# A change to a kernel

A Trainium2 kernel in raw Bass. Each change is traced through the code before it is run; then its result is given, and at the end why.

## The inputs

From the reference program:

~~~python
kernel_name = 'mk_conv_preact_d2_conv_nchw512_r2_ba38c7'
~~~

The reference program's inputs, by name, type and shape:

~~~text
x: float32 [4, 256, 32, 32]
L0_conv_ln_w: float32 [256]
L0_conv_ln_b: float32 [256]
L0_conv_q_w: float32 [256, 256]
L0_conv_k_w: float32 [256, 256]
L0_conv_v_w: float32 [256, 256]
L0_conv_o_w: float32 [256, 256]
L0_conv_W1: float32 [8, 32, 32]
L0_conv_b1: float32 [8, 1, 32]
L0_conv_ttt_ln_w: float32 [8, 32]
L0_conv_ttt_ln_b: float32 [8, 32]
L0_conv_lr_w: float32 [8, 1, 256]
L0_conv_lr_b: float32 [8, 1, 1]
L0_conv_tok_idx_delta: float32 [16]
L0_conv_post_w: float32 [256]
L0_conv_post_b: float32 [256]
L1_conv_W: float32 [256, 281]
L1_conv_bias: float32 [256]
~~~

## The kernel

This version passes the check below. Parts that the changes do not touch are left out, as marked.

~~~python
from contextlib import ExitStack
import numpy as np
import concourse.bass as bass
from concourse import mybir
F32 = mybir.dt.float32
ALU = mybir.AluOpType
ACT = mybir.ActivationFunctionType
AX = mybir.AxisListType
ds = bass.ds
P = 128
B, C, H, W_ = 4, 256, 32, 32
N = H * W_
NT = B * N
J = C // P
NH, HD, CS = 8, 32, 16
NC = N // CS
E = 2
BLK = 512
NBLK = NT // BLK
PER = N // BLK
GROUP = 8
KS = 5
S = KS * KS
PAD = KS // 2
RB = 4
NRB = H // RB
XW = W_ + 2 * PAD
EPS_GN, EPS_LN, EPS_IN, EPS_NORM = 1e-5, 1e-5, 1e-6, 1e-6
CONST = dict(ident=P, mean_c=P, mean_g=P, chunk_ones=P, emask=E, emask_k=E, causal=E * CS, inv_t=CS,
             shift_on=7, shift_off=7, spread=8 * E * HD)
PARAM = dict(ln_w=J, ln_b=J, post_w=J, post_b=J, conv_b=J, g=E, bb=E, g_row=HD, b1_row=HD,
             delta=CS, lr_b=1, w1=J * HD)
def columns(widths):
    at, out = 0, {}
    for name, w in widths.items():
        out[name] = (at, w)
        at += w
    return out, at
CONST_AT, NCONST = columns(CONST)
PARAM_AT, NPARAM = columns(PARAM)
def build(nc, x, out, wq, wk, wv, wo, wlr, wx, ws, params, consts, rope):
    ctx = ExitStack()
    with ctx:
        def sb(name, shape):
            return ctx.enter_context(nc.sbuf_tensor(name, shape, F32))
        def sem(name):
            return ctx.enter_context(nc.semaphore(name))
        X = sb("X", [P, J, NT])
        KP = sb("KP", [P, J, NT])
        QP = sb("QP", [P, J, NT])
        TK = sb("TK", [P, J, 2, NT])
        TT, KN = TK[:, :, 0, :], TK[:, :, 1, :]
        par = sb("par", [P, NPARAM])
        small = sb("small", [P, 512])
        lrh = sb("lrh", [P, NC, B])
        wsm = sb("wsm", [P, J, C])
        work = sb("work", [P, 7712])
        def pcol(name, i=0, n=1, rows=P):
            at = PARAM_AT[name][0] + i
            return par[0:rows, at:at + n]
        used = [0]
        def scol(n):
            used[0] += n
            assert used[0] <= 512
            return small[:, used[0] - n:used[0]]
# ... lines 66 to 69 left out
        amask = scol(E * CS)
        upd_mask = scol(E)
        w0 = scol(J * HD)
        b0 = scol(HD)
        stat = scol(J * B * 2 * 6)
        mv = scol(J * B * 2)
        gm = scol(J * B * 2)
        gdev = scol(J * B)
        tok = scol(CS)
        one = scol(1)
        sqrt_warm = scol(1)
        counts = []
        def value(eng, v):
            if isinstance(v, int):
                return v
            r = eng.alloc_register(f"count{len(counts)}")
            counts.append(r)
            eng.reg_mov(r, v)
            return eng.snap(r, min_val=1, max_val=1 << 12)
        class Carve:
            def __init__(self):
                self.at = 0
            def __call__(self, *dims):
                n = int(np.prod(dims))
                v = work[:, self.at:self.at + n]
                self.at += n
                assert self.at <= work.shape[1], self.at
                if len(dims) == 1:
                    return v
                names = "abcdef"[:len(dims)]
                return v.rearrange(f"p ({' '.join(names)}) -> p {' '.join(names)}",
                                   **dict(zip(names, dims)))
        PS = ctx.enter_context(nc.psum_tensor("PS", [P, 8, BLK], F32))
        cst = sb("cst", [P, NCONST])
        ones_blk = sb("ones_blk", [P, P])
        mask2 = sb("mask2", [P, B * 2 * E * CS])
        pick = sb("pick", [P, 4, P])
        def ccol(name, i=0, n=None, rows=P):
            at, w = CONST_AT[name]
            n = w - i if n is None else n
            return cst[0:rows, at + i:at + i + n]
        ident, mean_c, mean_g = ccol("ident"), ccol("mean_c"), ccol("mean_g")
        def group_norm(block, src, tag, extra_vector=None, extra_loads=None, have_stats=False):
            s_bn, s_mv, s_g1, s_gc, s_dev, s_g2, s_var, s_sd, s_r, s_a = (
                sem(f"{tag}_{n}") for n in ("bn", "mv", "g1", "gc", "dev", "g2", "var", "sd", "r", "a"))
            s_in = [sem(f"{tag}_in{b}") for b in range(B)]
            s_par = sem(f"{tag}_par")
            st = stat.rearrange("p (b h j s) -> p b h j s", b=B, h=PER, s=6)
            @block.sync
            def _(sp):
                if extra_loads:
                    extra_loads(sp, s_in, s_par)
            @block.vector
            def _(dve):
                for b in range(0 if have_stats else B):
                    for j in range(J):
                        if extra_loads:
                            dve.wait_ge(s_in[b], 16)
                        for h in range(PER):
                            nc.vector.bn_stats(
                                st[:, b, h, j, :],
                                src[:, j, b * N + h * BLK:b * N + (h + 1) * BLK]).then_inc(s_bn, 1)
                    if b == 0 and extra_vector:
                        extra_vector(dve, s_par)
                if not have_stats:
                    dve.wait_ge(s_bn, B * J * PER)
                for k in range(B * J):
                    nc.vector.bn_aggr(mv[:, 2 * k:2 * k + 2], st[:, k // J, :, k % J, :]).then_inc(s_mv, 1)
                dve.wait_ge(s_g1, 1)
                nc.vector.tensor_copy(gm, PS[:, 0, 0:2 * B * J]).then_inc(s_gc, 1)
                dve.wait_ge(s_gc, 1)
                dve.wait_ge(s_mv, B * J)
                m2 = mv.rearrange("p (k t) -> p k t", t=2)
                g2 = gm.rearrange("p (k t) -> p k t", t=2)
                nc.vector.tensor_tensor(gdev, m2[:, :, 0], g2[:, :, 0], ALU.subtract).then_inc(s_dev, 1)
                dve.wait_ge(s_dev, 1)
                nc.vector.tensor_tensor(gdev, gdev, gdev, ALU.mult).then_inc(s_dev, 1)
                dve.wait_ge(s_g2, 1)
                nc.vector.tensor_tensor(gdev, PS[:, 1, 0:B * J], g2[:, :, 1], ALU.add).then_inc(s_var, 1)
                dve.wait_ge(s_sd, 1)
                nc.vector.reciprocal(gn_a, gn_a).then_inc(s_r, 1)
                dve.wait_ge(s_r, 1)
                nc.vector.scalar_tensor_tensor(gn_c, g2[:, :, 0], -1.0, gn_a, ALU.mult, ALU.mult
                                               ).then_inc(s_a, 1)
            @block.tensor
            def _(pe):
                if extra_loads:
                    pe.wait_ge(s_par, 32)
                pe.wait_ge(s_mv, B * J)
                nc.tensor.matmul(PS[:, 0, 0:2 * B * J], mean_g, mv, start=True, stop=True).then_inc(s_g1, 1)
                pe.wait_ge(s_dev, 2)
                nc.tensor.matmul(PS[:, 1, 0:B * J], mean_g, gdev, start=True, stop=True).then_inc(s_g2, 1)
            @block.scalar
            def _(act):
                if extra_loads:
                    act.wait_ge(s_k0, 3)
                    nc.scalar.activation(sqrt_warm, eps5, ACT.Sqrt)
                act.wait_ge(s_var, 1)
                nc.scalar.activation(gn_a, gdev, ACT.Sqrt, bias=eps5).then_inc(s_sd, 1)
# ... lines 169 to 171 left out
        sq = carve(J, BLK)
        sd = carve(P)
        kc, ksw = carve(2, BLK), carve(2, BLK)
        wkv = carve(J, 2 * C)
        wl = carve(J, HD)
        sum_x, sum_sq = carve(BLK), carve(BLK)
        wvw = wsm
        lrt = sb("lrt", [P, 8 * B * NH])
        s_k0 = sem("s_k0")
        s_pick = sem("pick_rows")
        s_wl0 = sem("wl_zero")
        s_w, s_rt, s_sp2 = sem("s_w"), sem("ropetab"), sem("spread_table")
        FIRST = CONST_AT["spread"][0]
# ... lines 185 to 198 left out
        with nc.Block() as block:
# ... lines 200 to 202 left out
                def link(ins):
                    n[0] += 1
                    ins.then_inc(s_d, 1)
                    dve.wait_ge(s_d, n[0])
                dve.wait_ge(s_par, 32)
                nc.vector.tensor_scalar(neg_g, pcol("g", 0, E), -1.0, None, ALU.mult).then_inc(s_d, 1)
                nc.vector.tensor_tensor(bbg, pcol("bb", 0, E), pcol("g", 0, E), ALU.mult).then_inc(s_d, 1)
                nc.vector.tensor_tensor(g2row, pcol("g_row", 0, HD), pcol("g_row", 0, HD), ALU.mult
                                        ).then_inc(s_d, 1)
                n[0] = 3
                link(nc.vector.tensor_tensor(tok, ccol("inv_t"), pcol("delta", 0, CS), ALU.add))
                link(nc.vector.tensor_scalar(tok, tok, 0.0, None, ALU.max))
                link(nc.vector.tensor_tensor(
                    amask.rearrange("p (e t) -> p e t", e=E),
                    ccol("causal").rearrange("p (e t) -> p e t", e=E),
                    tok.unsqueeze(1).broadcast_to([P, E, CS]), ALU.mult))
                link(nc.vector.tensor_scalar(amask, amask, -1.0, None, ALU.mult))
                link(nc.vector.tensor_scalar(upd_mask, ccol("emask"), tok[:, CS - 1:CS], -1.0,
                                             ALU.mult, ALU.mult))
                link(nc.vector.tensor_scalar(ones_blk[:, :], ccol("chunk_ones"), tok[:, CS - 1:CS], -1.0,
                                             ALU.mult, ALU.mult))
                w1 = pcol("w1", 0, J * HD).rearrange("p (j d) -> p j d", d=HD)
                link(nc.vector.tensor_reduce(gdev[:, 0:J], w1, AX.X, ALU.add))
                link(nc.vector.tensor_reduce(gdev[:, J:J + 1], pcol("b1_row", 0, HD), AX.X, ALU.add))
                link(nc.vector.scalar_tensor_tensor(
                    w0.rearrange("p (j d) -> p j d", d=HD),
                    gdev[:, 0:J].unsqueeze(2).broadcast_to([P, J, HD]), -1.0 / HD, w1, ALU.mult, ALU.add))
                link(nc.vector.scalar_tensor_tensor(
                    b0, gdev[:, J:J + 1].broadcast_to([P, HD]), -1.0 / HD, pcol("b1_row", 0, HD),
                    ALU.mult, ALU.add))
            @block.gpsimd
            def _(pool):
                pool.memset(eps5, EPS_GN).then_inc(s_k0, 1)
                pool.memset(eps6, EPS_IN).then_inc(s_k0, 1)
                pool.memset(one, 1.0).then_inc(s_k0, 1)
                pool.memset(wl, 0.0).then_inc(s_wl0, 1)
                pool.memset(pick[:, :, :], 0.0).then_inc(s_pick, 1)
                pool.wait_ge(s_pick, 1)
                for g in range(4):
                    pool.memset(pick[HD * g:HD * g + 1, g, :], 1.0).then_inc(s_pick, 1)
            group_norm(block, X, "gn1", derive, first_loads)
        swap = [(i + HD // 2) % HD for i in range(HD)]
        def blk_of(t, i):
            return t[:, ds(i * BLK, BLK)]
        def has(i, n):
            return not isinstance(i, int) or i + n < NBLK
        def layer_norm(tag, src, sq, sd, eps, w, b, scale, spread_bank, ready=None, sums=None, at=None):
            q = {n: sem(f"{tag}_{n}") for n in ("in", "mean", "xc", "sq", "var", "sd", "rs", "wide", "xh", "xn", "add",
                                               "addsq")}
            def tile(i, j):
                return src[:, j, ds((i if at is None else at[i]) * BLK, BLK)]
            def act_a(act, i):
                for j in range(J):
                    scale(act, i, j).then_inc(q["in"], 1)
            def pool_sum(pool, i, first):
                mean, there = value(pool, i + 0), value(pool, i * J + J)
                pool.wait_ge(s_k0, 2)
                pool.wait_ge(q["in"], there)
                if not first:
                    pool.wait_ge(q["mean"], mean)
                nc.gpsimd.tensor_tensor(sums[0], tile(i, 0), tile(i, 1), ALU.add).then_inc(q["add"], 1)
            def pool_sum_squares(pool, i, first):
                var, there = value(pool, i + 0), value(pool, i * J + J)
                pool.wait_ge(s_k0, 2)
                pool.wait_ge(q["sq"], there)
                if not first:
                    pool.wait_ge(q["var"], var)
                nc.gpsimd.tensor_tensor(sums[1], sq[:, 0, :], sq[:, 1, :], ALU.add).then_inc(q["addsq"], 1)
            def pe_mean(pe, i, first):
                if not first:
                    pe.wait_ge(q["xc"], i * J)
                if sums:
                    pe.wait_ge(q["add"], i + 1)
                    nc.tensor.matmul(PS[:, 0, :], mean_c, sums[0], start=True, stop=True
                                     ).then_inc(q["mean"], 1)
                    return
                pe.wait_ge(ready or q["in"], i * J + J)
                for j in range(J):
                    m = nc.tensor.matmul(PS[:, 0, :], mean_c, tile(i, j), start=(j == 0), stop=(j == J - 1))
                m.then_inc(q["mean"], 1)
            def dve_center(dve, i):
                dve.wait_ge(q["mean"], i + 1)
                for j in range(J):
                    nc.vector.tensor_tensor(tile(i, j), tile(i, j), PS[:, 0, :], ALU.subtract
                                            ).then_inc(q["xc"], 1)
            def act_square(act, i, first):
                if not first:
                    act.wait_ge(q["addsq" if sums else "var"], i + 0)
                for j in range(J):
                    act.wait_ge(s_k0, 2)
                    act.wait_ge(q["xc"], i * J + j + 1)
                    nc.scalar.activation(sq[:, j, :], tile(i, j), ACT.Square).then_inc(q["sq"], 1)
            def pe_var(pe, i, first):
                if not first:
                    pe.wait_ge(q["xh"], i * J)
                if sums:
                    pe.wait_ge(q["addsq"], i + 1)
                else:
                    pe.wait_ge(q["sq"], i * J + J)
                parts = (sums[1],) if sums else (sq[:, 0, :], sq[:, 1, :])
                for k, v in enumerate(parts):
                    for g in range(4):
                        m = nc.tensor.matmul(PS[HD * g:HD * g + HD, 1, 0:P], mean_c[:, 0:HD],
                                             v[:, g * P:(g + 1) * P], start=(k == 0),
                                             stop=(k == len(parts) - 1), skip_group_check=True)
                m.then_inc(q["var"], 1)
            def act_sd(act, i, first):
                act.wait_ge(q["var"], i + 1)
                if not first:
                    act.wait_ge(q["wide"], i + 0)
                nc.scalar.activation(sd, PS[:, 1, 0:P], ACT.Sqrt, bias=eps).then_inc(q["sd"], 1)
            def dve_invert(dve, i):
                dve.wait_ge(q["sd"], i + 1)
                nc.vector.reciprocal(sd, sd).then_inc(q["rs"], 1)
            def pe_widen(pe, i, first):
                if first:
                    pe.wait_ge(s_pick, 5)
                pe.wait_ge(q["rs"], i + 1)
                if not first:
                    pe.wait_ge(q["xh"], i * J)
                for g in range(4):
                    m = nc.tensor.matmul(PS[:, spread_bank, g * P:(g + 1) * P], pick[:, g, :], sd,
                                         start=True, stop=True, skip_group_check=True)
                m.then_inc(q["wide"], 1)
            def dve_scale(dve, i):
                dve.wait_ge(q["wide"], i + 1)
                for j in range(J):
                    nc.vector.tensor_tensor(tile(i, j), tile(i, j), PS[:, spread_bank, :], ALU.mult
                                            ).then_inc(q["xh"], 1)
            def act_affine(act, i):
                for j in range(J):
                    act.wait_ge(s_k0, 2)
                    act.wait_ge(q["xh"], i * J + j + 1)
                    nc.scalar.activation(tile(i, j), tile(i, j), ACT.Identity, scale=pcol(w, j),
                                         bias=pcol(b, j)).then_inc(q["xn"], 1)
            return q, tile, act_a, pe_mean, dve_center, act_square, pe_var, act_sd, dve_invert, pe_widen, dve_scale, \
                act_affine, pool_sum, pool_sum_squares
        ga8 = sb("ga8", [P, 2, J, NBLK])
        def spread_gn(dve, s):
            for k, src in enumerate((gn_a, gn_c)):
                for j in range(J):
                    nc.vector.tensor_copy(
                        ga8[:, k, j, :].rearrange("p (b h) -> p b h", h=PER),
                        src.rearrange("p (b j) -> p b j", j=J)[:, :, j].unsqueeze(2).broadcast_to([P, B, PER])
                    ).then_inc(s, 1)
        s_sp, s_qperm = sem("gn_spread"), sem("qperm")
        with nc.Block() as block:
            q1, xt, act_a, pe_mean, dve_center, act_square, pe_var, act_sd, dve_invert, pe_widen, dve_scale, \
                act_affine, pool_sum, pool_sum_squares = \
                layer_norm("ln1", X, sq, sd, eps5, "ln_w", "ln_b",
                           lambda act, i, j: nc.scalar.activation(
                               X[:, j, ds(i * BLK, BLK)], X[:, j, ds(i * BLK, BLK)], ACT.Identity,
                               scale=ga8[:, 0, j, ds(i, 1)], bias=ga8[:, 1, j, ds(i, 1)]),
                           1, sums=(sum_x, sum_sq))
            s_proj, s_kc, s_ksw, s_ksin, s_rope, s_tt, s_lr, s_kperm, s_ttf, s_tr, s_sig, s_spread, s_lrh = (
                sem(n) for n in ("proj", "kc", "ksw", "ksin", "rope", "tt", "lr", "kperm", "ttf", "lr_tr", "sig",
                                 "lr_spread", "lr_h"))
            NPJ = 7
            def rate_rows(i):
                if isinstance(i, int) and i == 0:
                    return lrt[:, 0:P]
                return X[:, 0, ds((i - 1) * BLK, P)]
            @block.sync
            def _(sp):
                def permute(i, first):
                    if not first:
                        sp.wait_ge(s_kperm, i * 128)
                    sp.wait_ge(s_rope, i * 2 * J + J)
                    for k in range(J):
                        for a2 in range(2):
                            for e in range(E):
                                a = 2 * k + a2
                                r = 2 * HD * a2 + HD * e
                                sp.dma_start(KN[HD * a:HD * a + HD, e, ds(i * BLK, BLK)],
                                             KP[r:r + HD, k, ds(i * BLK, BLK)]).then_inc(s_kperm, 16)
# ... lines 378 to 381 left out
                sp.wait_ge(s_sp2, 16)
            @block.tensor
            def _(pe):
                pe.wait_ge(s_w, 64)
                def proj(i, m, first):
                    if m < 2 * J:
                        lhs = lambda j: wkv[:, j, m * P:(m + 1) * P]
                    else:
                        lhs = lambda j: wvw[:, j, (m - 2 * J) * P:(m - 2 * J + 1) * P]
                    if not first:
                        if m < 2 * J:
                            pe.wait_ge(s_ksw, (i - 1) * (2 * J) + m + 1)
                        else:
                            pe.wait_ge(s_tt, (i - 1) * J + m - 2 * J + 1)
                        if m == 0:
                            pe.wait_ge(s_lr, i + 0)
                    for j in range(J):
                        mm = nc.tensor.matmul(PS[:, 2 + m, :], lhs(j), xt(i, j), start=(j == 0), stop=(j == J - 1))
                    mm.then_inc(s_proj, 1)
                def rates(i):
                    pe.wait_ge(s_ksw, value(pe, i * (2 * J) + 1))
                    for j in range(J):
                        for g in range(4):
                            mm = nc.tensor.matmul(PS[HD * g:HD * g + HD, 2, 0:P], wl[:, j, :],
                                                  xt(i, j)[:, g * P:(g + 1) * P], start=(j == 0),
                                                  stop=(j == J - 1), skip_group_check=True)
                    mm.then_inc(s_proj, 1)
                def body(i, first):
# ... lines 410 to 428 left out
                pe.wait_ge(s_lr, NBLK)
                pe.wait_ge(q1["xh"], NBLK * J)
                for i in range(NBLK):
                    tr = nc.tensor.transpose(PS[:, 1 + i // 4, (i % 4) * P:(i % 4 + 1) * P], rate_rows(i), ident)
                tr.then_inc(s_tr, 1)
                pe.wait_ge(s_sig, 2)
                pe.wait_ge(s_sp2, 16)
                pe.wait_ge(q1["xc"], NBLK * J)
                for n in range(8):
                    for e in range(E):
                        for a in range(4):
                            mm = nc.tensor.matmul(
                                PS[HD * a:HD * a + HD, 0, n * 8 * B:(n + 1) * 8 * B],
                                ccol("spread", (n * E + e) * HD, HD),
# ... lines 443 to 447 left out
                def rope_in(i, m, first):
                    t = m % 2
                    dve.wait_ge(s_proj, i * NPJ + m + 1)
                    if not (first and m < 2):
                        dve.wait_ge(s_rope, i * (2 * J) + m - 1)
                    h = ds((i % PER) * BLK, BLK)
                    nc.vector.tensor_tensor(kc[:, t, :], PS[:, 2 + m, :], cosT[:, h], ALU.mult).then_inc(s_kc, 1)
                    nc.vector.stream_shuffle(ksw[:, t, :], PS[:, 2 + m, :], swap).then_inc(s_ksw, 1)
                def finish_target(i):
                    dve.wait_ge(s_kperm, i * 128 + 128)
                    for j in range(J):
                        dve.wait_ge(s_tt, i * J + j + 1)
                        nc.vector.scalar_tensor_tensor(TT[:, j, ds(i * BLK, BLK)], KN[:, j, ds(i * BLK, BLK)],
                                                       pcol("g", j), TT[:, j, ds(i * BLK, BLK)],
                                                       ALU.mult, ALU.add).then_inc(s_ttf, 1)
                def body(i, first):
                    if has(i, 2):
                        dve_center(dve, i + 2)
                    if has(i, 1):
                        dve_invert(dve, i + 1)
                    for m in range(2 * J):
                        rope_in(i, m, first)
                        if m == J - 1 and has(i, 1):
                            dve_scale(dve, i + 1)
                    if not first:
                        finish_target(i - 1)
# ... lines 474 to 494 left out
            def _(pool):
                def rope_out(i, m):
                    t = m % 2
                    dst = (KP if m < J else QP)[:, m % J, ds(i * BLK, BLK)]
                    h = ds((i % PER) * BLK, BLK)
                    done = value(pool, i * (2 * J) + (m + 1))
                    pool.wait_ge(s_rt, 32)
                    pool.wait_ge(s_ksw, done)
                    nc.gpsimd.tensor_tensor(ksw[:, t, :], ksw[:, t, :], sinT[:, h], ALU.mult).then_inc(s_ksin, 1)
                    pool.wait_ge(s_rt, 32)
                    pool.wait_ge(s_ksin, done)
                    nc.gpsimd.tensor_tensor(dst, ksw[:, t, :], kc[:, t, :], ALU.add).then_inc(s_rope, 1)
                def body(i):
                    if has(i, 3):
                        pool_sum(pool, i + 3, False)
                    if has(i, 2):
                        pool_sum_squares(pool, i + 2, False)
                    for m in range(2 * J):
                        rope_out(i, m)
# ... lines 514 to 525 left out
                def v_out(i, j):
                    act.wait_ge(s_proj, i * NPJ + 2 * J + j + 2)
                    nc.scalar.activation(TT[:, j, ds(i * BLK, BLK)], PS[:, 2 + 2 * J + j, :], ACT.Identity,
                                         scale=neg_g[:, j:j + 1], bias=bbg[:, j:j + 1]).then_inc(s_tt, 1)
                def lr_out(i):
                    act.wait_ge(s_proj, i * NPJ + 2 * J + 1)
                    nc.scalar.activation(rate_rows(i), PS[:, 2, 0:P], ACT.Identity, bias=pcol("lr_b")
                                         ).then_inc(s_lr, 1)
                def body(i):
                    if has(i, 1):
                        act_sd(act, i + 1, False)
                    if has(i, 3):
                        act_a(act, i + 3)
                    if has(i, 2):
                        act_square(act, i + 2, False)
                    if has(i, 1):
                        act_affine(act, i + 1)
                    lr_out(i)
                    for j in range(J):
                        v_out(i, j)
# ... lines 546 to 567 left out
        R = [carve(J, B, HD + 2 * CS) for _ in range(2)]
        TKH = [carve(2, B, HD) for _ in range(2)]
        KHX = [carve(B, E, HD) for _ in range(2)]
        S1 = [carve(B * 2, CS) for _ in range(2)]
        AM = [carve(B, 2, E, CS) for _ in range(2)]
        Bs = [carve(B, HD) for _ in range(2)]
        Z1, ZC, PZ, TS, SQ, YL, YC, WX = (carve(B, HD) for _ in range(8))
        YY = carve(2, B, HD)
        GL = [carve(B, HD) for _ in range(2)]
        ZQ = [carve(B, HD) for _ in range(2)]
        SQQ, ZN, ZT = (carve(B, HD) for _ in range(3))
# ... lines 579 to 582 left out
        sums, cc = carve(2 * B), carve(2, B)
        def bc(v, n=HD):
            return v.unsqueeze(2).broadcast_to([P, v.shape[1], n])
        WB, BB, ZB, QB = 0, 2, (3, 4), (5, 6)
        ZW = HD + 2 * CS
        sq, sd = carve(J, BLK), carve(P)
        spare = KP[:, :, :].rearrange("p j n -> p (j n)")[:, 3 * J * (H + 2 * PAD) * W_:]
        wxt = spare[:, 0:J * C].rearrange("p (j c) -> p j c", j=J)
# ... lines 591 to 593 left out
        ORDER = [i * PER + h for h in range(PER) for i in range(B)]
        s_xr = [sem(f"xr{b}") for b in range(B)]
        def gain(act, i, j):
            return nc.scalar.activation(blk_of(TT[:, j, :], ORDER[i]), blk_of(TT[:, j, :], ORDER[i]), ACT.Identity,
                                        scale=pcol("g", j), bias=pcol("bb", j))
        q2, ot, act_a, pe_mean, dve_center, act_square, pe_var, act_sd, dve_invert, pe_widen, \
            dve_scale, act_affine, _, _ = \
            layer_norm("ln2", TT, sq, sd, eps6, "post_w", "post_b", gain,
                       4, ready=s_pre, at=ORDER)
        with nc.Block() as block:
            names = ("init wcopy bcopy kt2 qt2 qr kr tkh khx base qbase corr s1 am z p sq ss sz zc v sd r ts y yp m u u2 "
                     "yl c w yc gl upd attn zq sqq ssq sdq rq zn zt ot").split()
            q = {n: sem(f"scan_{n}") for n in names}
            def chunk(t, c):
                return t.rearrange("p j (b n) -> p (j b) n", b=B)[:, :, ds(c * CS, CS)]
            def past(c, n):
                return c >= n if isinstance(c, int) else n <= 4
            def run_chunks(eng, body):
                for c in range(4):
                    body(c, c % 2)
                with eng.Fori(2, NC // 2 - 2) as pair:
                    c = pair * 2
                    body(c, 0)
                    body(c + 1, 1)
                for c in range(NC - 4, NC):
                    body(c, c % 2)
            GAIN_AT, PRE_AT = NC // 2 + 8, NC - 8
            is_last = lambda c: isinstance(c, int) and c == NC - 1
            near_end = lambda c: isinstance(c, int) and c >= NC - 2
            @block.tensor
            def _(pe):
                for k in range(J):
                    nc.tensor.matmul(PS[:, WB + k, 0:B * HD].rearrange("p (b d) -> p b d", b=B), ident,
                                     w0[:, k * HD:(k + 1) * HD].unsqueeze(1).broadcast_to([P, B, HD]),
                                     start=True, stop=True, skip_group_check=True)
                nc.tensor.matmul(PS[:, BB, 0:B * HD].rearrange("p (b d) -> p b d", b=B), ident,
                                 b0.unsqueeze(1).broadcast_to([P, B, HD]), start=True, stop=True,
                                 skip_group_check=True).then_inc(q["init"], 1)
                def base(n, p, ready, state):
                    pe.wait_ge(q["init"], 1)
                    pe.wait_ge(q["kt2"], ready)
                    pe.wait_ge(q["qr"], ready)
                    pe.wait_ge(q["kr"], min(n + 1, NC - 1) if isinstance(n, int) else ready)
                    pe.wait_ge(q["wcopy"], state)
                    for b in range(B):
                        for k in range(J):
                            for a2 in range(2):
                                r, a = 2 * HD * a2, 2 * k + a2
                                mm = nc.tensor.matmul(
                                    PS[HD * a:HD * a + HD, ZB[p], b * ZW:b * ZW + ZW],
                                    KT2[p][r:r + 64, k * B + b, :, :].rearrange("p e t -> p (e t)"),
                                    R[p][r:r + 64, k, b, :], start=(b == 0), stop=False,
                                    skip_group_check=True)
                    mm.then_inc(q["base"], 1)
                def grads(width, bank, p, part):
                    for b in range(B):
                        for a in range(4):
                            mm = nc.tensor.matmul(PS[HD * a:HD * a + HD, bank, b * width:b * width + HD],
                                                  AM[p][HD * a:HD * a + HD, b, part, :, :].rearrange(
                                                      "p e t -> p (e t)"),
                                                  GL[p][HD * a:HD * a + HD, b, :],
                                                  start=False, stop=True, skip_group_check=True)
                    return mm
                def update(p):
                    for b in range(B):
                        for a in range(4):
                            k, a2 = divmod(a, 2)
                            nc.tensor.matmul(PS[2 * HD * a2:2 * HD * a2 + 2 * HD, WB + k, b * HD:b * HD + HD],
                                             KHX[p][HD * a:HD * a + HD, b, :, :].rearrange("p e d -> p (e d)"),
                                             GL[p][HD * a:HD * a + HD, b, :],
                                             start=False, stop=True, skip_group_check=True)
                    for a in range(4):
                        rows = slice(HD * a, HD * a + HD)
                        mm = nc.tensor.matmul(PS[rows, BB, 0:B * HD], ones_blk[rows, rows],
                                              GL[p][rows, :, :].rearrange("p b d -> p (b d)"),
                                              start=False, stop=True, skip_group_check=True)
                    mm.then_inc(q["upd"], 1)
                def body(c, p):
                    o = 1 - p
                    done, now, nxt = value(pe, c), value(pe, c + 1), value(pe, c + 2)
                    before = value(pe, c - 1) if past(c, 2) else None
                    if past(c, 1):
                        pe.wait_ge(q["init"], 1)
# ... lines 677 to 684 left out
                        grads(HD, QB[o], o, 0).then_inc(q["attn"], 1)
                    else:
                        base(0, 0, 1, 1)
                    if not is_last(c):
# ... lines 689 to 694 left out
                    for b in range(B):
                        for k in range(J):
                            for a2 in range(2):
                                r, a = 2 * HD * a2, 2 * k + a2
                                mm = nc.tensor.matmul(
                                    PS[HD * a:HD * a + HD, QB[p], b * HD:b * HD + HD],
                                    QT2[p][r:r + 64, k * B + b, :, :].rearrange("p e t -> p (e t)"),
                                    R[o][r:r + 64, k, b, 0:HD], start=(b == 0), stop=False,
                                    skip_group_check=True)
                    mm.then_inc(q["qbase"], 1)
                run_chunks(pe, body)
# ... lines 706 to 709 left out
                def project(i, first):
# ... lines 711 to 715 left out
                    for m in range(J):
# ... lines 717 to 720 left out
                        for j in range(J):
                            mm = nc.tensor.matmul(PS[:, 2 + m, :], wsm[:, j, m * P:(m + 1) * P], ot(i, j),
                                                  start=(j == 0), stop=(j == J - 1))
                        mm.then_inc(s_o, 1)
# ... lines 725 to 732 left out
            def _(dve):
                def rows_of(c, p):
                    if past(c, 2):
                        dve.wait_ge(q["khx"], c - 1)
                    nc.vector.transpose(
                        TKH[p].rearrange("p s b d -> p (s b d)"),
                        TK[:, :, :, :].rearrange("p e s (b n) -> p (s b) e n", b=B)[:, :, :, ds(c * CS, CS)]
                    ).then_inc(q["tkh"], 1)
                def out_rows(c, p):
                    dve.wait_ge(q["attn"], c + 1)
                    if past(c, 2):
                        dve.wait_ge(q["zn"], c - 1)
                    nc.vector.tensor_tensor(ZQ[p], PS[:, QB[p], 0:B * HD].rearrange("p (b d) -> p b d", b=B),
                                            Bs[p], ALU.add).then_inc(q["zq"], 1)
                def out_var(c):
                    dve.wait_ge(q["sqq"], c + 1)
                    nc.vector.tensor_reduce(ssq, SQQ, AX.X, ALU.add).then_inc(q["ssq"], 1)
                def out_r(c):
                    dve.wait_ge(q["sdq"], c + 1)
                    o = 1 - c % 2
                    nc.vector.reciprocal(sdq[o], sdq[o]).then_inc(q["rq"], 1)
                def out_turn(c):
                    dve.wait_ge(q["zn"], c + 1)
                    nc.vector.transpose(ZT.rearrange("p b d -> p (b d)"), ZN.rearrange("p b d -> p (b d)")
                                        ).then_inc(q["zt"], 1)
                def body(c, p):
                    zb = PS[:, ZB[p], 0:B * ZW].rearrange("p (b n) -> p b n", b=B)[:, :, 0:HD]
                    if past(c, 1):
                        dve.wait_ge(q["corr"], c + 0)
                    else:
                        dve.wait_ge(q["s1"], 1)
                    dve.wait_ge(q["bcopy"], max(c, 1) if isinstance(c, int) else c + 0)
                    nc.vector.tensor_tensor(Z1, zb, Bs[1 - p] if past(c, 1) else Bs[0], ALU.add
                                            ).then_inc(q["z"], 1)
                    dve.wait_ge(q["z"], c + 1)
# ... lines 768 to 777 left out
                    if past(c, 4):
                        out_turn(c - 4)
                    dve.wait_ge(q["sd"], c + 1)
                    dve.wait_ge(q["tkh"], c + 1)
                    nc.vector.tensor_tensor(TS, TKH[p][:, 0, :, :], bc(sd1), ALU.mult).then_inc(q["ts"], 1)
                    dve.wait_ge(q["v"], c + 1)
                    if past(c, 3):
                        dve.wait_ge(q["sdq"], c - 2)
                        nc.vector.reciprocal(vq[p], vq[p]).then_inc(q["r"], 1)
                    else:
                        nc.vector.reciprocal(var1[p], var1[p]).then_inc(q["r"], 1)
                    dve.wait_ge(q["ts"], c + 1)
# ... lines 790 to 834 left out
                def statistics(i):
                    for m in range(J):
                        dve.wait_ge(s_x1, i * J + m + 1)
                        nc.vector.bn_stats(
                            stat.rearrange("p (k s) -> p k s", s=6)[:, ORDER[i] * J + m, :],
                            blk_of(KN[:, m, :], ORDER[i])).then_inc(s_st2, 1)
# ... lines 841 to 854 left out
                def blocks(c, p):
                    if past(c, 2):
                        pool.wait_ge(q["base"], c - 1)
                    nc.gpsimd.tensor_tensor(
                        KT2[p], chunk(KP, c).unsqueeze(2).broadcast_to([P, J * B, E, CS]),
                        ccol("emask_k").unsqueeze(1).unsqueeze(3).broadcast_to([P, J * B, E, CS]),
                        ALU.mult).then_inc(q["kt2"], 1)
                def queries(c, p):
                    if past(c, 2):
                        pool.wait_ge(q["base"], c - 1)
                    nc.gpsimd.tensor_copy(R[p].rearrange("p k b n -> p (k b) n")[:, :, HD:HD + CS],
                                          chunk(QP, c)).then_inc(q["qr"], 1)
                def masks(c, p):
                    pool.wait_ge(q["s1"], c + 1)
                    if past(c, 2):
                        pool.wait_ge(q["attn"], c - 1)
                    nc.gpsimd.tensor_tensor(
                        AM[p].rearrange("p b s e t -> p (b s) e t"),
                        S1[p].unsqueeze(2).broadcast_to([P, 2 * B, E, CS]),
                        mask2.rearrange("p (k e t) -> p k e t", e=E, t=CS), ALU.mult).then_inc(q["am"], 1)
                def out_norm(c, p):
                    if past(c, 1):
                        pool.wait_ge(q["zt"], c + 0)
                    nc.gpsimd.tensor_tensor(ZN, ZQ[p], bc(sdq[1 - p]), ALU.mult).then_inc(q["zn"], 1)
# ... lines 879 to 902 left out
                def pre(i):
                    for j in range(J):
                        pool.wait_ge(q2["in"], i * J + j + 1)
                        pool.wait_ge(s_qperm, 16 * 2 * J * E)
                        nc.gpsimd.tensor_tensor(blk_of(TT[:, j, :], ORDER[i]), blk_of(TT[:, j, :], ORDER[i]),
                                                blk_of(X[:, j, :], ORDER[i]), ALU.add).then_inc(s_pre, 1)
                def residual(i):
                    pool.wait_ge(s_xr[ORDER[i] // PER], 16)
                    for m in range(J):
                        pool.wait_ge(s_oc, i * J + m + 1)
                        nc.gpsimd.tensor_tensor(blk_of(KN[:, m, :], ORDER[i]), blk_of(X[:, m, :], ORDER[i]),
                                                blk_of(KN[:, m, :], ORDER[i]), ALU.add).then_inc(s_x1, 1)
# ... lines 915 to 929 left out
            def _(act):
                wb = PS[:, WB:WB + J, 0:B * HD].rearrange("p k (b d) -> p k b d", b=B)
                def state_w(p):
                    for k in range(J):
                        w = nc.scalar.activation(R[p][:, k, :, 0:HD], wb[:, k, :, :], ACT.Copy)
                    return w
                def state_b(p):
                    nc.scalar.activation(Bs[p], PS[:, BB, 0:B * HD].rearrange("p (b d) -> p b d", b=B),
                                         ACT.Copy).then_inc(q["bcopy"], 1)
                def khx(c, p):
                    act.wait_ge(q["tkh"], c + 1)
                    for e in range(E):
                        kx = nc.scalar.activation(KHX[p][:, :, e, :], TKH[p][:, 1, :, :], ACT.Copy,
                                                  scale=upd_mask[:, e:e + 1])
                    kx.then_inc(q["khx"], 1)
                def next_k(c, p):
                    if past(c, 2):
                        act.wait_ge(q["base"], c - 1)
                    nc.scalar.activation(R[p].rearrange("p k b n -> p (k b) n")[:, :, HD + CS:ZW],
                                         chunk(KP, c + 1), ACT.Copy).then_inc(q["kr"], 1)
                def qt2(c, p):
                    if past(c, 2):
                        act.wait_ge(q["qbase"], c - 1)
                    for e in range(E):
                        a = nc.scalar.activation(QT2[p][:, :, e, :], chunk(QP, c), ACT.Copy,
                                                 scale=ccol("emask_k", e, 1))
                    a.then_inc(q["qt2"], 1)
                def products(c, p):
                    act.wait_ge(q["base"], c + 1)
                    nc.scalar.activation(
                        S1[p].rearrange("p (b s) t -> p b (s t)", b=B),
                        PS[:, ZB[p], 0:B * ZW].rearrange("p (b n) -> p b n", b=B)[:, :, HD:ZW],
                        ACT.Identity, bias=one).then_inc(q["s1"], 1)
                def out_square(c, p):
                    act.wait_ge(q["zq"], c + 1)
                    nc.scalar.activation(SQQ, ZQ[p], ACT.Square).then_inc(q["sqq"], 1)
                def out_sd(c, p):
                    act.wait_ge(q["ssq"], c + 1)
                    if past(c, 2):
                        act.wait_ge(q["zn"], c - 1)
                    nc.scalar.activation(sdq[1 - p], ssq, ACT.Sqrt, bias=eps6, scale=1.0 / HD).then_inc(q["sdq"], 1)
                def out_store(c):
                    act.wait_ge(q["zt"], c + 1)
                    nc.scalar.activation(
                        TT.rearrange("p e (b n) -> p e b n", b=B)[:, :, :, ds(c * CS, CS)],
                        ZT.rearrange("p b (e t) -> p e b t", e=E), ACT.Copy).then_inc(q["ot"], 1)
                def body(c, p):
                    act.wait_ge(q["z"], c + 1)
                    nc.scalar.activation(SQ, Z1, ACT.Square).then_inc(q["sq"], 1)
                    act.wait_ge(q["ss"], c + 1)
                    nc.scalar.activation(sd1, ss, ACT.Sqrt, bias=eps6, scale=1.0 / HD).then_inc(q["sd"], 1)
                    if past(c, 1):
                        act.wait_ge(q["u2"], c + 0)
# ... lines 983 to 1013 left out
                def output(i):
                    for m in range(J):
                        act.wait_ge(s_o, i * J + m + 1)
                        nc.scalar.activation(blk_of(X[:, m, :], ORDER[i]), PS[:, 2 + m, :], ACT.Copy
                                             ).then_inc(s_oc, 1)
                def follow(i):
                    if i > 0:
                        output(i - 1)
                    if has(i, 1):
                        act_sd(act, i + 1, False)
                    if has(i, 2):
                        act_square(act, i + 2, False)
                    if has(i, 4):
                        act_a(act, i + 4)
                    if has(i, 1):
                        act_affine(act, i + 1)
# ... lines 1030 to 1063 left out
        NXP = J * XW * W_
        XP = [flat(KP)[:, s * NXP:(s + 1) * NXP].rearrange("p (j r x) -> p j r x", j=J, x=W_)
              for s in range(3)]
        NG = NRB * KS * XW
        GW = KS * W_
        G = flat(QP)[:, 0:NG]
        STAGES = [(NRB * KS, XW, 16, 20), (NRB * KS, 20, 8, 12), (NRB * KS, 12, 4, 8),
                  (NRB * KS, 8, 2, 6), (NRB * KS, 6, 1, KS)]
        FIRST_BIT = 2
        carve = Carve()
        DST, SRC = [], [G.rearrange("p (r w) -> p r w", w=XW)]
        at = [flat(QP), NG]
# ... lines 1076 to 1083 left out
        TMP = [flat(X)[:, k * 2048:k * 2048 + r * kept].rearrange("p (r w) -> p r w", w=kept)
               for k, (r, w, _, kept) in zip((0, 1, 2, 0, 1), STAGES)]
        YB = [TT[:, 1, s * 2048:(s + 1) * 2048].rearrange("p (k n) -> p k n", k=PER * J)
              for s in range(2)]
        DN = carve(NRB, S)
        DSQ = carve(NRB, S)
        nrm = carve(NRB)
        DT = carve(N)
        ov = out.rearrange("b (j p) n -> p j b n", p=P)
        with nc.Block() as block:
# ... lines 1094 to 1099 left out
            NS = len(STAGES)
            CV = PER * J
            CB = (2, 3, 6, 7)
            @block.sync
            def _(sp):
                def store(b, p, h):
                    if b == B - 1 and h == PER - 1:
                        sp.wait_ge(s_ylast, 1)
                        sp.wait_ge(s_y, b * CV + (h + 1) * J - 1)
                    else:
                        sp.wait_ge(s_y, b * CV + (h + 1) * J)
                    for o in range(J):
                        sp.dma_start(ov[:, o, ds(b, 1), h * BLK:(h + 1) * BLK].rearrange("p b n -> p (b n)"),
                                     YB[p][:, h * J + o, :]).then_inc(s_out[p], 16)
# ... lines 1114 to 1119 left out
            def _(pool):
# ... lines 1121 to 1126 left out
                def fin(b, p, k):
                    h, o = divmod(k, J)
                    pool.wait_ge(s_relu, b * CV + k + 1)
                    nc.gpsimd.tensor_tensor(YB[p][:, k, :], YB[p][:, k, :],
                                            KN[:, o, ds(b * N + h * BLK, BLK)], ALU.add).then_inc(s_y, 1)
                for b in range(B):
                    for k in range(CV - (b == B - 1)):
                        fin(b, b % 2, k)
            @block.tensor
            def _(pe):
                pe.wait_ge(s_w2, 32)
                pe.wait_ge(s_pad, 1)
                def gram(b):
                    pe.wait_ge(s_xg, b * J + J)
                    for g in range(NRB // 2):
                        if b or g >= 2:
                            pe.wait_ge(s_gs, b * (NRB // 2) + g - 1)
                        for rb in (2 * g, 2 * g + 1):
                            for j in range(J):
                                for r in range(RB):
                                    row = RB * rb + r
                                    mm = nc.tensor.matmul(
                                        PS[W_ * r:W_ * r + W_, g % 2, (rb % 2) * GW:(rb % 2 + 1) * GW],
                                        XP[b % 3][:, j, PAD + row, :],
# ... lines 1151 to 1153 left out
                def conv(b, k):
                    h, o = divmod(k, J)
                    if b:
                        pe.wait_ge(s_relu, (b - 1) * CV + k + 1)
                    for j in range(J):
                        nc.tensor.matmul(PS[:, CB[k], :], wxt[:, j, o * P:(o + 1) * P],
                                         XP[b % 3][:, j, PAD + 16 * h:PAD + 16 * h + 16, :].rearrange(
                                             "p r x -> p (r x)"), start=(j == 0), stop=False)
                def turn(b):
                    pe.wait_ge(s_dn, b + 1)
                    if b:
                        pe.wait_ge(s_dtc, b * 2)
                    for rb in range(NRB):
                        tr = nc.tensor.transpose(PS[0:S, 4 + rb // 4, (rb % 4) * P:(rb % 4 + 1) * P],
                                                 DN[:, rb, :], ident)
                        if rb % 4 == 3:
                            tr.then_inc(s_dt, 1)
                def described(b, k):
                    h, o = divmod(k, J)
                    pe.wait_ge(s_dtc, b * 2 + h + 1)
                    nc.tensor.matmul(PS[:, CB[k], :], wsw[0:S, o * P:(o + 1) * P],
                                     DT[0:S, h * BLK:(h + 1) * BLK], start=False, stop=True
                                     ).then_inc(s_conv, 1)
# ... lines 1177 to 1190 left out
            def _(dve):
                def body(b, first):
# ... lines 1193 to 1203 left out
                    D = DST[-1].rearrange("p (a r) w -> p a (r w)", r=KS)
# ... lines 1205 to 1223 left out
                def scale(b):
                    if b >= 3:
                        act.wait_ge(s_conv, (b - 2) * CV)
                    for j in range(J):
                        nc.scalar.activation(
                            XP[b % 3][:, j, PAD:PAD + H, :].rearrange("p r x -> p (r x)"),
                            KN[:, j, b * N:(b + 1) * N], ACT.Identity, scale=gn_a[:, b * J + j:b * J + j + 1],
                            bias=gn_c[:, b * J + j:b * J + j + 1]).then_inc(s_xg, 1)
                def evacuate(b):
                    if b:
                        act.wait_ge(s_st, (b - 1) * NS + 1)
                    for g in range(NRB // 2):
                        act.wait_ge(s_gram, b * (NRB // 2) + g + 1)
                        nc.scalar.activation(
                            G.rearrange("p (a r x) -> p a r x", a=NRB, x=XW)[:, 2 * g:2 * g + 2, :, PAD:PAD + W_]
                            .rearrange("p a r x -> p (a r) x"),
                            PS[:, g % 2, 0:2 * GW].rearrange("p (r x) -> p r x", x=W_), ACT.Copy
                        ).then_inc(s_gs, 1)
                def norm(b):
                    act.wait_ge(s_dss, b + 1)
                    nc.scalar.activation(nrm, nrm, ACT.Sqrt, bias=eps6).then_inc(s_dsd, 1)
                def descriptor(b):
                    if b:
                        act.wait_ge(s_conv, b * CV)
                    for h in range(2):
                        act.wait_ge(s_dt, b * 2 + h + 1)
                        nc.scalar.activation(DT[0:S, h * BLK:(h + 1) * BLK], PS[0:S, 4 + h, :], ACT.Copy
                                             ).then_inc(s_dtc, 1)
                def relu(b):
                    p = b % 2
                    if b >= 2:
                        act.wait_ge(s_out[p], (b // 2) * 16 * CV)
                    for k in range(CV):
                        h, o = divmod(k, J)
                        act.wait_ge(s_conv, b * CV + k + 1)
                        nc.scalar.activation(YB[p][:, k, :], PS[:, CB[k], :], ACT.Relu,
                                             bias=pcol("conv_b", o)).then_inc(s_relu, 1)
# ... lines 1261 to 1272 left out
def constants():
# ... lines 1274 to 1294 left out
    rope = np.stack([np.tile(np.concatenate([cos, cos]), (P // HD, 1)),
                     np.tile(np.concatenate([-sin, sin]), (P // HD, 1))], 1)
    return np.ascontiguousarray(table), np.ascontiguousarray(rope.astype(np.float32))
def kernel(x, L0_conv_ln_w, L0_conv_ln_b, L0_conv_q_w, L0_conv_k_w, L0_conv_v_w, L0_conv_o_w, L0_conv_W1,
# ... lines 1299 to 1304 left out
    rows = [4 * e + g for g in range(4) for e in range(E)]
    def stationary(w):
        return np.ascontiguousarray(a(w).T.reshape(J, P, -1).transpose(1, 0, 2))
    def by_head(w):
        return a(w).reshape(NH, HD, C)[paired].reshape(C, C)
    def channels(v):
        return a(v).reshape(J, P).T
    pars = dict(
# ... lines 1313 to 1317 left out
        delta=np.tile(a(L0_conv_tok_idx_delta)[None], (P, 1)),
        lr_b=np.tile(a(L0_conv_lr_b).reshape(NH, 1), (P // NH, 1)),
# ... lines 1320 to 1332 left out
    aps = {k: nc.dram_tensor(f"in_{k}", arrays[k].shape, F32, kind="ExternalInput").ap() for k in order}
    o = nc.dram_tensor("out_0", (B, C, N), F32, kind="ExternalOutput").ap()
# ... lines 1335 to 1339 left out
~~~

## The check

Each version is built for the chip and then run in the instruction-level simulator with its race detector on. The run must end, and the outputs must be finite and agree with the reference within bounds. A version can fail by a data race, a semaphore race, a deadlock, NaN or inf, wrong values, a read of memory that it has not written, or a refusal by the build. The simulator fills memory that was never written with NaN and refuses most reads of bytes that still belong to an earlier tile. The race detector takes semaphore waits and drains, with what follows from them, as order. Queue order serves between TensorE's matmuls and transposes, except in the row-tile case below; on another engine it does not order a compute instruction's write after an earlier compute instruction's read, whatever the distance. It also counts as data races, when nothing orders them, two engines on one PSUM bank and 32-partition quadrant, reads included; two matmuls from different row tiles of one tiling mode into one bank and quadrant; and two Pool instructions in which different Q7 cores both read or both write the same 16 partitions, the cores being counted from each operand's start partition. A wait on an engine's compute instruction covers its earlier compute instructions. Most reads of SBUF or PSUM bytes last written under another tensor's name are refused, padding included.

## Change 1, to the kernel above

~~~diff
--- before.py
+++ after.py
@@ -103,7 +103,7 @@
         cst = sb("cst", [P, NCONST])
         ones_blk = sb("ones_blk", [P, P])
         mask2 = sb("mask2", [P, B * 2 * E * CS])
-        pick = sb("pick", [P, 4, P])
+        pick = sb("pick", [P, P])
         def ccol(name, i=0, n=None, rows=P):
             at, w = CONST_AT[name]
             n = w - i if n is None else n
@@ -236,10 +236,10 @@
                 pool.memset(eps6, EPS_IN).then_inc(s_k0, 1)
                 pool.memset(one, 1.0).then_inc(s_k0, 1)
                 pool.memset(wl, 0.0).then_inc(s_wl0, 1)
-                pool.memset(pick[:, :, :], 0.0).then_inc(s_pick, 1)
+                pool.memset(pick[:, :], 0.0).then_inc(s_pick, 1)
                 pool.wait_ge(s_pick, 1)
                 for g in range(4):
-                    pool.memset(pick[HD * g:HD * g + 1, g, :], 1.0).then_inc(s_pick, 1)
+                    pool.memset(pick[HD * g:HD * g + 1, :], 1.0).then_inc(s_pick, 1)
             group_norm(block, X, "gn1", derive, first_loads)
         swap = [(i + HD // 2) % HD for i in range(HD)]
         def blk_of(t, i):
@@ -321,7 +321,8 @@
                 if not first:
                     pe.wait_ge(q["xh"], i * J)
                 for g in range(4):
-                    m = nc.tensor.matmul(PS[:, spread_bank, g * P:(g + 1) * P], pick[:, g, :], sd,
+                    rows = slice(HD * g, HD * g + HD)
+                    m = nc.tensor.matmul(PS[:, spread_bank, g * P:(g + 1) * P], pick[rows, :], sd[rows, :],
                                          start=True, stop=True, skip_group_check=True)
                 m.then_inc(q["wide"], 1)
             def dve_scale(dve, i):
~~~

### Trace

1. Hunks in order.
   - Hunk 1: `pick` shrinks from `[P, 4, P]` to `[P, P]`, SBUF only.
   - Hunk 2: the zero memset covers `pick[:, :]`; four memsets of 1.0 go to row 32g, all 128 columns. Semaphore `s_pick` keeps five increments.
   - Hunk 3: `pe_widen` matmuls take `pick[rows, :]` and `sd[rows, :]` with rows 32g..32g+31, so K falls from 128 to 32. The outputs stay `PS[:, spread_bank, g*P:(g+1)*P]`, one bank, all 128 partitions.

2. Values. Before, `pick[:, g, :]` was one only on row 32g, so the product gave `sd[32g, n]` on every output partition. After, `pick[rows, :]` has one on its first row, 32g, and zeros on 31 others. The product is again `sd[32g, n]`. Shapes: lhsT [32, 128], rhs [32, 128], out [128, 128]. The arithmetic is unchanged.

3. Initialisation. The zero memset increments `s_pick` to 1; `pool.wait_ge(s_pick, 1)` holds the next memsets; four more bring 5. PE on first use has `pe.wait_ge(s_pick, 5)`. Start partitions 0, 32, 64, 96 belong to Q7 cores 0, 2, 4, 6, each one row. Are two one-row memsets in conflict? Their cores and partitions are distinct, and so are the bytes. The wait orders each after the zero fill. This closes.

4. Reads of `sd`. `act_sd` writes all 128 partitions, `dve_invert` rewrites them, and `pe.wait_ge(q["rs"], i + 1)` precedes the matmuls. Each slice is a subset of that. The later `sd` after `sq, sd = carve(J, BLK), carve(P)` is also [P, 128], passed to `ln2`. Row slicing of either is legal.

5. Operand legality. Both operands start at the same partition, 32g. The Trainium skill's tensor engine page allows row tiles at 0/32/64/96 taken from the operands' start in SBUF, with the output's start choosing the column tile; the output starts at 0 with M = 128. So the four matmuls sit on tile positions (0,0), (32,0), (64,0), (96,0): K = 32 rows by 128 columns. No shape is refused on the printed lines.

6. PSUM question: do the four matmuls, now in different row tiles, write one bank and quadrant? For `ln1`, `spread_bank` is 1; for `ln2` it is 4. Take g = 0 and g = 1 in `ln1`: the first writes `PS[:, 1, 0:128]`, the second `PS[:, 1, 128:256]`. Both are in bank 1, partitions 0–127, all four quadrants. Columns are disjoint but bank and quadrant are the same.

7. Is there an order between them? The loop issues all four with no wait inside; only `m.then_inc(q["wide"], 1)` after the loop marks the last. The Trainium skill's PSUM page says different row tiles may not access one PSUM bank at the same time, that software must synchronise them, and that two TensorE writes from different row tiles of one tiling mode into one bank × quadrant raise the collision error. Disjoint columns do not help: a different address in the same bank × quadrant still collides. The tensor engine page adds that row-tiled matmuls run concurrently, starting about 4 ns apart. The check's queue order for TensorE excludes row tiles. So nothing orders g = 0 against g = 1.

8. Do other code paths in this kernel make such a pattern harmless? `update` uses rows `HD * a` with outputs at `PS[rows, BB, ...]`: row and column tile move together, so quadrants differ. `grads` writes `PS[HD * a:HD * a + HD, bank, ...]` the same way. In `pe_var` the rows are all 128 and the output quadrant varies. None of these puts different row tiles into one quadrant, as `pe_widen` now does.

9. `start=True` on each: `first_mm` clears the bank's bits but not data, and each group is a single matmul, so values survive that. It adds no value fault.

10. Remaining waits: `q["xh"]` for later blocks and `q["wide"]` counts one per block are untouched, so no deadlock follows. SBUF shrinks by 1536 bytes per partition.

11. Finding. The numbers and counts hold, but the four matmuls in `pe_widen` write one bank and all quadrants from four row tiles without an order between them. It occurs at the first layer-norm block on every run. The forecast is a data race in the PSUM bank sense.

Verdict before the run: it fails with a data race (chance of passing: 4 in 100).

### Result

The version failed with a data race.

~~~text
PsumBankConflict: PSUM bank conflict (core 0): PE WRITE(PS) and the earlier PE WRITE(PS) both use PSUM bank 1, partitions 0-31, and nothing orders them: the earlier instruction is PE instruction #9 and engine PE is only synchronized with PE instructions through #8. PSUM collision: two Tensor Engine matmuls from different row tiles (stationary operands at SBUF partitions 0 and 32, tiling mode 32x128) write the same PSUM bank quadrant (partitions 0-127 and 0-127) without ordering. The PE array runs different row tiles of one tiling mode concurrently; on trn2 this is NRT error 1004 (PSUM_COLLISION) at 4 or more fp32 columns per matmul and silently wrong sums at 1-2 columns.
Prior Instruction I-321 :  PE Matmult wait:S[ln1_rs]>=1 out=[dt.float32@PS_set+512:[[4096, 128], [1, 128]]] in=[dt.float32@work_set+3072:[[7712, 32], [1, 128]], dt.float32@pick_set:[[128, 32], [1, 128]]] start_tensor_calc=True stop_tensor_calc=True tile_size=(32, 128) tile_position=(0, 0) 
Current Instruction I-322 :  PE Matmult out=[dt.float32@PS_set+640:[[4096, 128], [1, 128]]] in=[dt.float32@work_set+249856:[[7712, 32], [1, 128]], dt.float32@pick_set+4096:[[128, 32], [1, 128]]] start_tensor_calc=True stop_tensor_calc=True tile_size=(32, 128) tile_position=(32, 0) 
~~~

## Trying a fix

Steps 6 and 7 found this. The message pairs PE instructions #9 and the next one, I-321 and I-322: `pe_widen` with g = 0 and g = 1 for `ln1`, tile positions (0, 0) and (32, 0), writing bank 1 with no wait between.

~~~diff
--- before.py
+++ after.py
@@ -249,5 +249,5 @@
         def layer_norm(tag, src, sq, sd, eps, w, b, scale, spread_bank, ready=None, sums=None, at=None):
             q = {n: sem(f"{tag}_{n}") for n in ("in", "mean", "xc", "sq", "var", "sd", "rs", "wide", "xh", "xn", "add",
-                                               "addsq")}
+                                               "addsq", "row0", "row1", "row2")}
             def tile(i, j):
                 return src[:, j, ds((i if at is None else at[i]) * BLK, BLK)]
@@ -322,7 +322,11 @@
                     pe.wait_ge(q["xh"], i * J)
                 for g in range(4):
+                    if g:
+                        pe.wait_ge(q[f"row{g - 1}"], i + 1)
                     rows = slice(HD * g, HD * g + HD)
                     m = nc.tensor.matmul(PS[:, spread_bank, g * P:(g + 1) * P], pick[rows, :], sd[rows, :],
                                          start=True, stop=True, skip_group_check=True)
+                    if g < 3:
+                        m.then_inc(q[f"row{g}"], 1)
                 m.then_inc(q["wide"], 1)
             def dve_scale(dve, i):
~~~

Each of the first three matmuls raises its own semaphore once per block, and the next waits for i + 1, so the four row tiles run in order in both norms. Block to block, the `xh` wait follows `dve_scale`, which waited for `wide`. The `wide` count stays one per block. Six more semaphores are the risk: a semaphore limit in left-out lines, which seems unlikely. Chance of passing: 88 in 100.

The patched version passed the check.

The run confirms that one wait between successive row tiles clears the collision and that six more semaphores build. The patched version was not run on a chip. The patch cures the fault and keeps the small `pick` and the K = 32 slices; it gives up the overlap of the four row tiles. The forecast's "seems unlikely" on limits was a guess at left-out lines. The printed code shows no other place to mend.

## Why change 1 failed

The deciding rule is on the Trainium skill's PSUM page and in the message: different row tiles of one tiling mode may not write one bank and quadrant unordered, and queue order does not serve across row tiles. Before the change each matmul contracted over all 128 partitions, so the four shared one row tile and queue order was enough.

A chip would be harmed: page and message both give error 1004 at 4 or more columns, and here there are 128.

The trace in hindsight. The forecast was right. Steps 6 and 7 decided it.

Step 3 is false where it says "Start partitions 0, 32, 64, 96 belong to Q7 cores 0, 2, 4, 6". Cores count from the operand's start partition, so each one-row memset runs on core 0, and the step's claim that their cores are distinct is false too. Its closing still holds: the rows differ and `pool.wait_ge(s_pick, 1)` orders each after the zero fill.

Step 8 says of `update` that "row and column tile move together", which is not so for its `KHX` loop: the outputs go to `2 * HD * a2` in `WB + k`. Those four still differ in bank or quadrant. The failing version reached the simulator, which settles step 5's operand doubt, and the patched version passed with the same sliced operands, which bears out steps 2 and 10.

To carry over. When a change slices a matmul's contraction rows to groups of 32 or 64 partitions, check that matmuls from different row tiles of one tiling mode go to different PSUM banks or quadrants, or have a wait or an explicit drain between them; disjoint columns of one bank are not enough.
